# A change to a kernel

A Trainium2 kernel in Tile for eight cores. Each change is traced through the code before it is run; then its result is given, and at the end why.

## The inputs

From the reference program:

~~~python
kernel_name = 'mk_conv_seq_d2_conv_nchw256_b52492'
def setup_float32(seed: int = 0):
    np.random.seed(seed)
    _w = jnp.asarray
    def _rec_inputs():
        import jax
        import jax.numpy as jnp
        _gk = jax.random.key(0)
        x = -0.0005207 + 1.001 * jax.random.normal(jax.random.fold_in(_gk, 1), (2, 256, 64, 64), jnp.float32)
        return x
    x = _rec_inputs()
    def _L0_conv_setup():
        import jax, jax.numpy as jnp
        import numpy as np
        C = 256
        NUM_HEADS = 4
        REDUCTION = 4
        RED = C // REDUCTION
        HEAD_DIM = RED // NUM_HEADS
        SCALE = HEAD_DIM ** (-0.5)
        LN_EPS = 1e-05
        key = jax.random.key(0)
        ks = jax.random.split(key, 9)
        B, H, W = (2, 64, 64)
        x = jax.random.normal(ks[0], (B, C, H, W), dtype=jnp.float32)
        norm_w = jnp.ones((C,), jnp.float32)
        norm_b = jnp.zeros((C,), jnp.float32)
        qkv_w = jax.random.normal(ks[1], (3 * RED, C), jnp.float32) * C ** (-0.5)
        out_w = jax.random.normal(ks[2], (C, RED), jnp.float32) * RED ** (-0.5)
        conv1_w = jax.random.normal(ks[3], (C // 2, C), jnp.float32) * C ** (-0.5)
        conv1_b = jax.random.normal(ks[4], (C // 2,), jnp.float32) * 0.01
        conv2_w = jax.random.normal(ks[5], (1, C // 2), jnp.float32) * (C // 2) ** (-0.5)
        conv2_b = jax.random.normal(ks[6], (1,), jnp.float32) * 0.01
        gamma = jnp.ones((1,), jnp.float32) * 0.5
        return {'x': x, 'norm_w': norm_w, 'norm_b': norm_b, 'qkv_w': qkv_w, 'out_w': out_w, 'conv1_w': conv1_w, 'conv1_b': conv1_b, 'conv2_w': conv2_w, 'conv2_b': conv2_b, 'gamma': gamma}
    _L0_conv_all = _L0_conv_setup()
    _L0_conv_in = {k: v for k, v in _L0_conv_all.items() if k in ('norm_w', 'norm_b', 'qkv_w', 'out_w', 'conv1_w', 'conv1_b', 'conv2_w', 'conv2_b', 'gamma', )}
    del _L0_conv_all
    def _L1_conv_setup():
        import jax, jax.numpy as jnp
        import numpy as np
        HEADS = 4
        key = jax.random.key(0)
        ks = jax.random.split(key, 5)
        return {'x': jax.random.normal(ks[0], (2, 256, 64, 64), dtype=jnp.float32), 'w_qkv': jax.random.normal(ks[1], (768, 256), dtype=jnp.float32) * 0.02, 'b_qkv': jax.random.normal(ks[2], (768,), dtype=jnp.float32) * 0.02, 'w_out': jax.random.normal(ks[3], (256, 256), dtype=jnp.float32) * 0.02, 'b_out': jax.random.normal(ks[4], (256,), dtype=jnp.float32) * 0.02}
    _L1_conv_all = _L1_conv_setup()
    _L1_conv_in = {k: v for k, v in _L1_conv_all.items() if k in ('w_qkv', 'b_qkv', 'w_out', 'b_out', )}
    del _L1_conv_all
    return {
        "x": x,
        "L0_conv_norm_w": _L0_conv_in["norm_w"],
        "L0_conv_norm_b": _L0_conv_in["norm_b"],
        "L0_conv_qkv_w": _L0_conv_in["qkv_w"],
        "L0_conv_out_w": _L0_conv_in["out_w"],
        "L0_conv_conv1_w": _L0_conv_in["conv1_w"],
        "L0_conv_conv1_b": _L0_conv_in["conv1_b"],
        "L0_conv_conv2_w": _L0_conv_in["conv2_w"],
        "L0_conv_conv2_b": _L0_conv_in["conv2_b"],
        "L0_conv_gamma": _L0_conv_in["gamma"],
        "L1_conv_w_qkv": _L1_conv_in["w_qkv"],
        "L1_conv_b_qkv": _L1_conv_in["b_qkv"],
        "L1_conv_w_out": _L1_conv_in["w_out"],
        "L1_conv_b_out": _L1_conv_in["b_out"],
    }
def setup_inputs():
    return {k: jnp.asarray(v).astype(jnp.bfloat16) for k, v in setup_float32(0).items()}
~~~

## The kernel

This version passes the check below.

~~~python
from concourse import bass, mybir
from concourse.dve_ops import TENSOR_TENSOR_REDUCE
from concourse.masks import make_identity
from concourse.kernels.custom_comms.mesh import tile_mesh_allgather_device
BF = mybir.dt.bfloat16
F32 = mybir.dt.float32
ACT = mybir.ActivationFunctionType
ALU = mybir.AluOpType
AX = mybir.AxisListType
GROUPS = [list(range(8))]
class InOrder:
    def __init__(self, tc, engine):
        self._tc, self._engine = tc, engine
    def __getattr__(self, name):
        f = getattr(self._engine, name)
        def call(*a, **k):
            return self._tc.keep_in_program_order(f(*a, **k))
        return call
def input_shard_spec():
    return {}
def kernel(tc, ins, outs):
    nc = tc.nc
    x = ins["x"][:, :, :, :]
    out = outs[0][:, :, :, :]
    xr = x.rearrange("b (j p) h w -> b p j (h w)", p=128)
    outr = out.rearrange("b (j p) h w -> b p j (h w)", p=128)
    with (
        tc.sbuf_pool(name="const", bufs=1) as cp,
        tc.sbuf_pool(name="work", bufs=2) as wp,
        tc.psum_pool(name="ps", bufs=2) as pp,
    ):
        pe, dve, act = InOrder(tc, nc.tensor), InOrder(tc, nc.vector), InOrder(tc, nc.scalar)
        pid = nc.sync.partition_id()
        nc.scalar.preload_act_table_set("exp_and_others")
        def misc(shape, dt, name):
            return pp.tile(shape, dt, name=name, tag="misc", bufs=2)
        xall = [cp.tile([128, 8, 2, 512], BF, name=f"xall{b}", tag="big", bufs=2) for b in range(2)]
        def load_chunk(b, j):
            off = ((pid + j) % 8) * 512 if j else pid * 512
            nc.sync.dma_start(out=xall[b][:, j, :, :], in_=xr[b, :, :, bass.ds(off, 512)])
        wq0 = cp.tile([96, 2, 256], BF, name="wq0")
        nc.scalar.dma_start(out=wq0[:], in_=ins["L0_conv_qkv_w"].rearrange("(t p) c -> p t c", p=96))
        nwb = cp.tile([96, 256], BF, name="nwb")
        nc.scalar.dma_start(out=nwb[:], in_=ins["L0_conv_norm_w"][:].partition_broadcast(96))
        nbb = cp.tile([96, 256], BF, name="nbb")
        nc.scalar.dma_start(out=nbb[:], in_=ins["L0_conv_norm_b"][:].partition_broadcast(96))
        for j in range(8):
            load_chunk(0, j)
        ident = cp.tile([128, 128], BF, name="ident")
        make_identity(nc, ident[:])
        mhalf = cp.tile([128, 4], F32, name="mhalf")
        nc.gpsimd.memset(mhalf[:], -0.5)
        ones = cp.tile([128, 1], BF, name="ones")
        nc.vector.memset(ones[:], 1.0 / 256)
        gam = cp.tile([128, 1], BF, name="gam")
        ow0 = cp.tile([128, 2, 64], BF, name="ow0")
        c1 = cp.tile([128, 256], BF, name="c1")
        b1 = cp.tile([128, 1], BF, name="b1")
        w2 = cp.tile([128, 1], BF, name="w2")
        b2 = cp.tile([128, 1], BF, name="b2")
        wqk = cp.tile([128, 3, 2, 256], BF, name="wqk")
        bq1 = cp.tile([128, 3, 2], BF, name="bq1")
        wo = cp.tile([128, 2, 4, 2, 64], BF, name="wo")
        bo = cp.tile([128, 2], BF, name="bo")
        def late_loads():
            ld = nc.sync.dma_start
            ld(out=gam[:], in_=ins["L0_conv_gamma"][:].partition_broadcast(128))
            ld(out=ow0[:], in_=ins["L0_conv_out_w"].rearrange("(t p) r -> p t r", p=128))
            ld(out=c1[:], in_=ins["L0_conv_conv1_w"][:, :])
            ld(out=b1[:], in_=ins["L0_conv_conv1_b"][:].unsqueeze(1))
            ld(out=w2[:], in_=ins["L0_conv_conv2_w"].rearrange("a o -> o a"))
            ld(out=b2[:], in_=ins["L0_conv_conv2_b"][:].partition_broadcast(128))
            wsrc = ins["L1_conv_w_qkv"].rearrange("(q e s d) c -> e d s q c", q=2, e=2, s=3)
            bsrc = ins["L1_conv_b_qkv"].rearrange("(q e s d) -> e d s q", q=2, e=2, s=3)
            for e in range(2):
                for s in range(3):
                    ld(out=wqk[64 * e:64 * e + 64, s], in_=wsrc[e, :, s])
                    ld(out=bq1[64 * e:64 * e + 64, s, :], in_=bsrc[e, :, s, :])
            for dup in range(2):
                for t in range(2):
                    ld(out=wo[:, t, :, dup, :], in_=ins["L1_conv_w_out"][128 * t:128 * t + 128, :].rearrange("p (h r) -> p h r", h=4))
            ld(out=bo[:], in_=ins["L1_conv_b_out"].rearrange("(t p) -> p t", p=128))
        w1 = cp.tile([96, 2, 256], F32, name="w1")
        wm = cp.tile([96, 2], F32, name="wm")
        wc = cp.tile([96, 2, 256], BF, name="wc")
        wT = cp.tile([128, 2, 257], BF, name="wT")
        wTk = wT[:, :, 0:128].rearrange("p t (h e) -> p t h e", h=4)
        dve.memset(wT[:, :, 0:193], 0.0)
        dve.memset(wT[:, :, 192:193], 1.0 / 256)
        kT = [cp.tile([128, 8, 512], BF, name=f"kT{b}") for b in range(2)]
        v0 = [cp.tile([128, 32, 4, 17], BF, name=f"v0{b}") for b in range(2)]
        qT = [cp.tile([128, 512], BF, name=f"qT{b}") for b in range(2)]
        rst = [cp.tile([128, 32], F32, name=f"rst{b}") for b in range(2)]
        stg = cp.tile([128, 4, 4, 32], BF, name="stg")
        padm = cp.tile([96, 4, 32], BF, name="padm")
        dve.memset(stg[:], 0.0)
        dve.memset(padm[:], 0.0)
        for b in range(2):
            dve.memset(v0[b][:, :, :, 16:17], 0.25)
        for t in range(2):
            dve.custom_op(TENSOR_TENSOR_REDUCE, out=w1[:, t, :], in0=wq0[:, t, :], in1=nwb[:], s0=0.0, s1=1.0, accum_out=wm[:, t:t + 1])
        dve.tensor_scalar_mul(wm[:], wm[:], 1.0 / 256)
        for t in range(2):
            dve.tensor_scalar(wc[:, t, :], w1[:, t, :], wm[:, t:t + 1], None, op0=ALU.subtract)
        xsq00 = wp.tile([128, 2, 512], BF, name="xsq", bufs=1)
        act.activation(xsq00[:], xall[0][:, 0, :, :], ACT.Square)
        pt = misc([128, 2, 192], BF, "pt")
        for ct in range(2):
            for t in range(2):
                pe.transpose(pt[:, ct, 96 * t:96 * t + 96], wc[:, t, 128 * ct:128 * ct + 128], ident[:96, :96])
        dve.tensor_copy(wT[:, :, 128:192], pt[:, :, 128:192])
        act.copy(wT[:, :, 193:257], pt[:, :, 0:64])
        dve.tensor_copy(wTk[:, :, :, 0:16], pt[:, :, 64:128].rearrange("p t (h d) -> p t h d", h=4))
        bcol = cp.tile([96, 2], F32, name="bcol")
        bcolb = cp.tile([96, 2], BF, name="bcolb")
        bqc = cp.tile([128, 1], F32, name="bqc")
        brow = cp.tile([128, 64], F32, name="brow")
        def bias_q():
            for t in range(2):
                dve.custom_op(TENSOR_TENSOR_REDUCE, out=w1[:, t, :], in0=wq0[:, t, :], in1=nbb[:], s0=0.0, s1=1.0, accum_out=bcol[:, t:t + 1])
            dve.tensor_copy(bcolb[:], bcol[:])
            dve.tensor_copy(padm[0:64, :, 0:16], ident[0:64, 0:64].rearrange("p (h d) -> p h d", h=4))
            pb = pp.tile([128, 1], F32, name="pbq", tag="acc", bufs=2)
            pe.matmul(pb[:], padm[:].rearrange("p h e -> p (h e)"), bcolb[:, 0:1], start=True, stop=True)
            dve.tensor_copy(bqc[:], pb[:])
        def bias_v():
            bb = cp.tile([96, 128], BF, name="bb")
            dve.tensor_copy(bb[:], bcol[:, 1:2].to_broadcast([96, 128]))
            pb = misc([128, 96], F32, "pb")
            pe.matmul(pb[:], bb[:], ident[:96, :96], start=True, stop=True)
            dve.tensor_copy(brow[:], pb[:, 32:96])
        def chunk_k(b, j, xsq=None, tag="misc"):
            xc = xall[b][:, j, :, :]
            if xsq is None:
                xsq = wp.tile([128, 2, 512], BF, name="xsq", bufs=1)
                dve.tensor_mul(xsq[:], xc, xc)
            pk = pp.tile([128, 512], F32, name="pk0", tag=tag, bufs=2)
            for ct in range(2):
                pe.matmul(pk[:], wT[:, ct, 0:128], xc[:, ct, :], start=(ct == 0), stop=(ct == 1))
            dve.tensor_copy(kT[b][:, j, :], pk[:])
            return xsq
        def chunk_v(b, j, xsq):
            xc = xall[b][:, j, :, :]
            pst = misc([128, 4, 66], F32, "pst")
            for blk in range(4):
                sl = slice(128 * blk, 128 * blk + 128)
                for ct in range(2):
                    pe.matmul(pst[:, blk, 65:66], xsq[:, ct, sl], wT[:, ct, 192:193], start=(ct == 0), stop=(ct == 1))
                for ct in range(2):
                    pe.matmul(pst[:, blk, 0:65], xc[:, ct, sl], wT[:, ct, 128:193], start=(ct == 0), stop=(ct == 1))
            sx = wp.tile([128, 4], F32, name="sx")
            dve.tensor_copy(sx[:], pst[:, :, 64])
            msq = wp.tile([128, 4], F32, name="msq")
            dve.scalar_tensor_tensor(msq[:], sx[:], 16.0, sx[:], op0=ALU.mult, op1=ALU.mult)
            var = wp.tile([128, 4], F32, name="var")
            dve.scalar_tensor_tensor(var[:], pst[:, :, 65], 16.0, msq[:], op0=ALU.mult, op1=ALU.subtract)
            dve.tensor_scalar(var[:], var[:], 0.0, 16e-5, op0=ALU.max, op1=ALU.add)
            nc.gpsimd.tensor_tensor(rst[b][:, 4 * j:4 * j + 4], var[:], mhalf[:], op=ALU.pow)
            return pst
        def rb(b, j):
            return rst[b][:, 4 * j:4 * j + 4].unsqueeze(2).unsqueeze(3).to_broadcast([128, 4, 4, 16])
        def chunk_ve(b, j, pst):
            dve.tensor_mul(v0[b][:, 4 * j:4 * j + 4, :, 0:16], pst[:, :, 0:64].rearrange("p k (h d) -> p k h d", h=4), rb(b, j))
        def q_mm(b):
            pq = misc([128, 4, 64], F32, "pq0")
            xc = xall[b][:, 0, :, :]
            for blk in range(4):
                for ct in range(2):
                    pe.matmul(pq[:, blk, :], xc[:, ct, 128 * blk:128 * blk + 128], wT[:, ct, 193:257], start=(ct == 0), stop=(ct == 1))
            return pq
        def q_fin(b, pq):
            dve.tensor_mul(stg[:, :, :, 0:16], pq[:].rearrange("p k (h d) -> p k h d", h=4), rb(b, 0))
            ptq = misc([128, 512], BF, "ptq")
            for blk in range(4):
                pe.transpose(ptq[:, 128 * blk:128 * blk + 128], stg[:, blk, :, :].rearrange("p h d -> p (h d)"), ident[:])
            dve.tensor_scalar(qT[b][:], ptq[:], 4.0, bqc[:, 0:1], op0=ALU.mult, op1=ALU.add)
        o0 = {}
        acc0 = {}
        def s_l0(b, mt, hp):
            s = pp.tile([128, 2, 512], F32, name="s", tag="s", bufs=2)
            for e in range(2):
                r = slice(32 * (2 * hp + e), 32 * (2 * hp + e) + 32)
                pe.matmul(s[:, e, :], kT[b][r, mt // 4, 128 * (mt % 4):128 * (mt % 4) + 128],
                                 qT[b][r, :], start=True, stop=True, **({"tile_position": (96, 0)} if r.start == 96 else {}))
            return s
        def exp_(s, scale):
            p = wp.tile([128, 2, 512], BF, name="p", tag="p", bufs=4)
            act.activation(p[:], s[:], ACT.Exp, scale=scale)
            return p
        def av_l0(b, mt, hp, p):
            if mt == 0 and hp == 0:
                acc0[b] = pp.tile([128, 4, 4, 17], F32, name="acc0", tag="acc", bufs=2)
            acc = acc0[b]
            for e in range(2):
                h = 2 * hp + e
                for blk in range(4):
                    pe.matmul(acc[:, blk, h, :], p[:, e, 128 * blk:128 * blk + 128], v0[b][:, mt, h, :],
                                     start=(mt == 0 and h == 0 and blk == 0), stop=(mt == 31), skip_group_check=True)
            if mt == 31 and hp == 1:
                rs = wp.tile([128, 4, 4], F32, name="rs0")
                dve.reciprocal(rs[:], acc[:, :, :, 16])
                on = wp.tile([128, 4, 4, 16], F32, name="on0")
                dve.tensor_mul(on[:], acc[:, :, :, 0:16], rs[:].unsqueeze(3).to_broadcast([128, 4, 4, 16]))
                o0[b] = on
        def transpose_into(dst_fn, blocks):
            for i in range(0, len(blocks), 4):
                g = blocks[i:i + 4]
                pt = misc([128, 4, 128], BF, "ptw")
                for k, src in enumerate(g):
                    pe.transpose(pt[:, k, :], src, ident[:])
                dst_fn(i, len(g), pt)
        owT = cp.tile([64, 2, 128], BF, name="owT")
        c1T = cp.tile([128, 2, 128], BF, name="c1T")
        wqT = cp.tile([128, 3, 2, 2, 128], BF, name="wqT")
        woT = cp.tile([128, 4, 2, 128], BF, name="woT")
        bvrow = cp.tile([128, 256], F32, name="bvrow")
        def later_weights():
            dve.tensor_scalar_mul(ow0[:], ow0[:], gam[:, 0:1])
            pt = misc([64, 2, 128], BF, "pto")
            for t in range(2):
                pe.transpose(pt[:, t, :], ow0[:, t, :], ident[:])
            dve.tensor_copy(owT[:], pt[:])
            def cpc(i, n, pt):
                dve.tensor_copy(c1T[:], pt[:, 0:2, :])
            transpose_into(cpc, [c1[:, 128 * t:128 * t + 128] for t in range(2)])
        def later_weights2():
            wf = wqT[:].rearrange("p s q t o -> p (s q t) o")
            def cpq(i, n, pt):
                dve.tensor_copy(wf[:, i:i + n, :], pt[:, 0:n, :])
            transpose_into(cpq, [wqk[:, s, q, 128 * t:128 * t + 128] for s in range(3) for q in range(2) for t in range(2)])
            wof = woT[:].rearrange("p h t c -> p (h t) c")
            def cpo(i, n, pt):
                dve.tensor_copy(wof[:, i:i + n, :], pt[:, 0:n, :])
            transpose_into(cpo, [wo[:, t, h, :, :].rearrange("p e r -> p (e r)") for h in range(4) for t in range(2)])
            bvb = cp.tile([128, 2, 128], BF, name="bvb")
            dve.tensor_copy(bvb[:], bq1[:, 2, :].unsqueeze(2).to_broadcast([128, 2, 128]))
            pbv = misc([128, 256], F32, "pbv")
            for q in range(2):
                pe.matmul(pbv[:, 128 * q:128 * q + 128], bvb[:, q, :], ident[:], start=True, stop=True)
            dve.tensor_copy(bvrow[:], pbv[:])
        dyn = {}
        def dyn_proj(b):
            pd = misc([128, 512], F32, "pd")
            for ct in range(2):
                pe.matmul(pd[:], c1T[:, ct, :], xall[b][:, 0, ct, :], start=(ct == 0), stop=(ct == 1))
            d1 = wp.tile([128, 512], BF, name="d1")
            dve.tensor_scalar(d1[:], pd[:], b1[:, 0:1], 0.0, op0=ALU.add, op1=ALU.max)
            pdy = misc([128, 4], F32, "pdy")
            for blk in range(4):
                pe.matmul(pdy[:, blk:blk + 1], d1[:, 128 * blk:128 * blk + 128], w2[:], start=True, stop=True)
            dy = wp.tile([128, 4], F32, name="dy")
            dve.tensor_scalar(dy[:], pdy[:], b2[:, 0:1], None, op0=ALU.add)
            dyn[b] = dy
        x1 = [cp.tile([128, 2, 512], BF, name=f"x1{b}") for b in range(2)]
        q1 = [cp.tile([128, 2, 512], BF, name=f"q1{b}") for b in range(2)]
        pay = [cp.tile([128, 2064], BF, name=f"pay{b}") for b in range(2)]
        qs = [cp.tile([128, 8, 2, 8, 8], BF, name=f"qs{b}") for b in range(2)]
        qr = [cp.tile([128, 8, 2, 8, 8], BF, name=f"qr{b}") for b in range(2)]
        gat = [cp.tile([128, 8, 2064], BF, name=f"gat{b}") for b in range(2)]
        def l1_init(b):
            nc.gpsimd.memset(pay[b][:, 1024:2064].rearrange("p (k h d) -> p k h d", k=4, h=4)[:, :, :, 64:65], 1.0)
        def l0_out(b):
            ob = wp.tile([128, 4, 64], BF, name="ob")
            on = o0[b][:].rearrange("p k h d -> p k (h d)")
            dve.tensor_add(on, on, brow[:].unsqueeze(1).to_broadcast([128, 4, 64]))
            dve.tensor_mul(ob[:], on, dyn[b][:].unsqueeze(2).to_broadcast([128, 4, 64]))
            pt = misc([64, 512], BF, "pto0")
            for blk in range(4):
                pe.transpose(pt[:, 128 * blk:128 * blk + 128], ob[:, blk, :], ident[:])
            oT = wp.tile([64, 512], BF, name="oT0")
            dve.tensor_copy(oT[:], pt[:])
            for t in range(2):
                px = misc([128, 512], F32, "px")
                pe.matmul(px[:], owT[:, t, :], oT[:], start=True, stop=False)
                pe.matmul(px[:], ident[:], xall[b][:, 0, t, :], start=False, stop=True)
                th = wp.tile([128, 512], F32, name="th", bufs=1)
                act.activation(th[:], px[:], ACT.Tanh, scale=0.5)
                dve.tensor_scalar(x1[b][:, t, :], th[:], 0.5, 0.5, op0=ALU.mult, op1=ALU.add)
        def l1_proj(b):
            for q in range(2):
                pk = misc([128, 512], F32, "pk")
                for ct in range(2):
                    pe.matmul(pk[:], wqT[:, 1, q, ct, :], x1[b][:, ct, :], start=(ct == 0), stop=(ct == 1))
                dve.tensor_copy(pay[b][:, 512 * q:512 * q + 512], pk[:])
            wv = wqT[:, 2]
            pv4 = pay[b][:, 1024:2064].rearrange("p (k h d) -> p k h d", k=4, h=4)
            for k2 in range(2):
                pv = misc([128, 2, 256], F32, "pv")
                for kk in range(2):
                    blk = 2 * k2 + kk
                    for ct in range(2):
                        pe.matmul(pv[:, kk, :].rearrange("p (q o) -> p q o", q=2), x1[b][:, ct, 128 * blk:128 * blk + 128],
                                         wv[:, :, ct, :], start=(ct == 0), stop=(ct == 1))
                dve.tensor_add(pv4[:, 2 * k2:2 * k2 + 2, :, 0:64], pv[:].rearrange("p k (h d) -> p k h d", h=4),
                                     bvrow[:].rearrange("p (h d) -> p h d", h=4).unsqueeze(1).to_broadcast([128, 2, 4, 64]))
            for q in range(2):
                pq = misc([128, 512], F32, "pq")
                for ct in range(2):
                    pe.matmul(pq[:], wqT[:, 0, q, ct, :], x1[b][:, ct, :], start=(ct == 0), stop=(ct == 1))
                dve.tensor_scalar(qs[b][:, :, q, :, :].rearrange("p S i o -> p o S i"),
                                        pq[:].rearrange("p (o S i) -> p o S i", o=8, S=8), bq1[:, 0, q:q + 1], None, op0=ALU.add)
            with tc.collective(replica_groups=GROUPS, shared_outs=[gat[b][:], qr[b][:]], sems=1) as cc:
                (recv,) = cc.sems
                i1 = cc.remote_dma_broadcast_einops(gat[b][:], pay[b][:], remote_sem=recv, repeat="R p f -> S p R f")
                i2 = cc.remote_dma_broadcast_einops(qr[b][:].rearrange("p R q i o -> p R (q i o)"), qs[b][:].rearrange("p S q i o -> p S (q i o)"),
                                                    remote_sem=recv, rearrange="R p S f -> S p R f")
                cc.wait_inc(recv, i1 + i2, acquire=[gat[b][:], qr[b][:]])
        def l1_recv(b):
            for q in range(2):
                dve.tensor_copy(q1[b][:, q, :].rearrange("p (i R o) -> p i R o", i=8, R=8),
                                      qr[b][:, :, q, :, :].rearrange("p R i o -> p i R o"))
        y = [cp.tile([128, 2, 512], BF, name=f"y{b}") for b in range(2)]
        yg = {}
        acc1 = {}
        ob1 = {}
        def s_l1(b, q, mt):
            r, blk = divmod(mt, 4)
            s = pp.tile([128, 2, 512], F32, name="s", tag="s", bufs=2)
            for e in range(2):
                w = slice(64 * e, 64 * e + 64)
                pe.matmul(s[:, e, :], gat[b][w, r, 512 * q + 128 * blk:512 * q + 128 * blk + 128],
                                 q1[b][w, q, :], start=True, stop=True)
            return s
        def av_l1(b, q, mt, p):
            r, blk = divmod(mt, 4)
            if mt == 0:
                acc1[b, q] = [pp.tile([128, 4, 65], F32, name="acc1", tag="acc", bufs=2) for e in range(2)]
                if q == 0:
                    ob1[b] = wp.tile([128, 4, 4, 64], BF, name="ob1", bufs=1)
            accs = acc1[b, q]
            for e in range(2):
                vo = 1024 + blk * 260 + (2 * q + e) * 65
                for nb in range(4):
                    pe.matmul(accs[e][:, nb, :], p[:, e, 128 * nb:128 * nb + 128], gat[b][:, r, vo:vo + 65],
                                     start=(mt == 0 and nb == 0), stop=(mt == 31), skip_group_check=True)
            if mt == 31:
                for e in range(2):
                    rs = wp.tile([128, 4], F32, name="rs1")
                    dve.reciprocal(rs[:], accs[e][:, :, 64])
                    dve.tensor_mul(ob1[b][:, 2 * q + e, :, :], accs[e][:, :, 0:64], rs[:].unsqueeze(2).to_broadcast([128, 4, 64]))
        def l1_out(b):
            ob = ob1[b]
            for t in range(2):
                for e in range(2):
                    py = misc([128, 4, 64], F32, "py")
                    for h in range(4):
                        pe.matmul(py[:], woT[64 * e:64 * e + 64, h, t, :], ob[64 * e:64 * e + 64, h, :, :],
                                         start=(h == 0), stop=(h == 3))
                    pos = lambda a: a[:, t, :].rearrange("p (k e d) -> p k e d", k=4, e=2)[:, :, e, :]
                    dve.scalar_tensor_tensor(pos(y[b]), py[:], bo[:, t:t + 1], pos(x1[b]), op0=ALU.add, op1=ALU.add)
            yg[b] = cp.tile([128, 8, 1024], BF, name=f"yg{b}", tag="big", bufs=2)
            tile_mesh_allgather_device(tc, yg[b][:], y[b][:].rearrange("p t n -> p (t n)"), "R p f -> S p R f", replica_groups=GROUPS)
            for t in range(2):
                nc.sync.dma_start(out=outr[b, :, t, :].rearrange("p (r n) -> p r n", r=8),
                                  in_=yg[b][:].rearrange("p r (t n) -> p r t n", t=2)[:, :, t, :])
        groups = []
        for b in range(2):
            for mt in range(32):
                for hp in range(2):
                    groups.append((lambda b=b, mt=mt, hp=hp: s_l0(b, mt, hp), lambda p, b=b, mt=mt, hp=hp: av_l0(b, mt, hp, p), rst[b][:, mt:mt + 1]))
        for b in range(2):
            for q in range(2):
                for mt in range(32):
                    groups.append((lambda b=b, q=q, mt=mt: s_l1(b, q, mt), lambda p, b=b, q=q, mt=mt: av_l1(b, q, mt, p), 0.125))
        fill = {}
        def at(g, *fs):
            fill.setdefault(g, []).extend(fs)
        pend = {}
        def chunk_at(g, b, j):
            def f1():
                pend["x", b, j] = chunk_k(b, j)
            def f2():
                pend["v", b, j] = chunk_v(b, j, pend.pop(("x", b, j)))
                if j == 0:
                    pend["q", b] = q_mm(b)
            def f3():
                chunk_ve(b, j, pend.pop(("v", b, j)))
                if j == 0:
                    q_fin(b, pend.pop(("q", b)))
            at(g, f1)
            at(g + 1, f2)
            at(g + 2, f3)
        for j in range(1, 8):
            chunk_at(8 * j - 8, 0, j)
        for j in range(8):
            chunk_at(8 * j + 4 if j < 7 else 57, 1, j)
        at(0, late_loads)
        for j in range(8):
            at(1, lambda j=j: load_chunk(1, j))
        at(39, bias_v)
        at(40, later_weights, lambda: dyn_proj(0))
        at(50, later_weights2)
        at(54, lambda: l1_init(0), lambda: l1_init(1))
        at(64, lambda: l0_out(0))
        at(66, lambda: l1_proj(0))
        at(90, lambda: dyn_proj(1))
        at(110, lambda: l1_recv(0))
        at(176, lambda: l1_recv(1))
        at(128, lambda: l0_out(1))
        at(130, lambda: l1_proj(1))
        at(193, lambda: l1_out(0))
        pst = chunk_v(0, 0, xsq00)
        pq = q_mm(0)
        chunk_k(0, 0, xsq00, "acc")
        bias_q()
        q_fin(0, pq)
        chunk_ve(0, 0, pst)
        N = len(groups)
        ss = {g: groups[g][0]() for g in range(2)}
        for g in range(N):
            p = exp_(ss.pop(g), groups[g][2])
            if g + 2 < N:
                ss[g + 2] = groups[g + 2][0]()
            groups[g][1](p)
            for f in fill.get(g, []):
                f()
        l1_out(1)
~~~

## The check

Each version is built for the chip and then run in the instruction-level simulator with its race detector on. The run must end, and the outputs must be finite and agree with the reference within bounds. A version can fail by a data race, a semaphore race, a deadlock, NaN or inf, wrong values, a read of memory that it has not written, or a refusal by the build. The simulator fills memory that was never written with NaN and refuses most reads of bytes that still belong to an earlier tile. Tile gives a tile its slot at its first write; tiles of one tag take their slots in the order in which the code first writes them, while other ready work may be reordered; a deadlock over slots is found when the kernel is built.

## Change 1, to the kernel above

~~~diff
--- before.py
+++ after.py
@@ -34,10 +34,13 @@
         nc.scalar.preload_act_table_set("exp_and_others")
         def misc(shape, dt, name):
             return pp.tile(shape, dt, name=name, tag="misc", bufs=2)
-        xall = [cp.tile([128, 8, 2, 512], BF, name=f"xall{b}", tag="big", bufs=2) for b in range(2)]
+        xall = cp.tile([128, 8, 2, 512], BF, name="xall")
+        xown = cp.tile([128, 2, 512], BF, name="xown")
+        def xch(b, j):
+            return xall[:, j, :, :] if b == 0 else xown[:]
         def load_chunk(b, j):
             off = ((pid + j) % 8) * 512 if j else pid * 512
-            nc.sync.dma_start(out=xall[b][:, j, :, :], in_=xr[b, :, :, bass.ds(off, 512)])
+            nc.sync.dma_start(out=xch(b, j), in_=xr[b, :, :, bass.ds(off, 512)])
         wq0 = cp.tile([96, 2, 256], BF, name="wq0")
         nc.scalar.dma_start(out=wq0[:], in_=ins["L0_conv_qkv_w"].rearrange("(t p) c -> p t c", p=96))
         nwb = cp.tile([96, 256], BF, name="nwb")
@@ -46,12 +49,16 @@
         nc.scalar.dma_start(out=nbb[:], in_=ins["L0_conv_norm_b"][:].partition_broadcast(96))
         for j in range(8):
             load_chunk(0, j)
+        load_chunk(1, 0)
         ident = cp.tile([128, 128], BF, name="ident")
         make_identity(nc, ident[:])
         mhalf = cp.tile([128, 4], F32, name="mhalf")
         nc.gpsimd.memset(mhalf[:], -0.5)
-        ones = cp.tile([128, 1], BF, name="ones")
-        nc.vector.memset(ones[:], 1.0 / 256)
+        zero = cp.tile([128, 512], BF, name="zero")
+        dve.memset(zero[:], 0.0)
+        pw = pp.tile([128, 2, 512], F32, name="s", tag="s", bufs=2)
+        for i in range(9):
+            pe.matmul(pw[:, i % 2, :], zero[:, 0:128], zero[:], start=True, stop=True)
         gam = cp.tile([128, 1], BF, name="gam")
         ow0 = cp.tile([128, 2, 64], BF, name="ow0")
         c1 = cp.tile([128, 256], BF, name="c1")
@@ -83,37 +90,48 @@
         w1 = cp.tile([96, 2, 256], F32, name="w1")
         wm = cp.tile([96, 2], F32, name="wm")
         wc = cp.tile([96, 2, 256], BF, name="wc")
-        wT = cp.tile([128, 2, 257], BF, name="wT")
-        wTk = wT[:, :, 0:128].rearrange("p t (h e) -> p t h e", h=4)
-        dve.memset(wT[:, :, 0:193], 0.0)
-        dve.memset(wT[:, :, 192:193], 1.0 / 256)
-        kT = [cp.tile([128, 8, 512], BF, name=f"kT{b}") for b in range(2)]
-        v0 = [cp.tile([128, 32, 4, 17], BF, name=f"v0{b}") for b in range(2)]
-        qT = [cp.tile([128, 512], BF, name=f"qT{b}") for b in range(2)]
-        rst = [cp.tile([128, 32], F32, name=f"rst{b}") for b in range(2)]
-        stg = cp.tile([128, 4, 4, 32], BF, name="stg")
+        wT = cp.tile([128, 2, 193], BF, name="wT")
+        dve.memset(wT[:, :, 128:129], 1.0 / 256)
+        kT0 = cp.tile([128, 8, 512], BF, name="kT0")
+        v00 = cp.tile([128, 32, 4, 17], BF, name="v00")
+        pay0 = cp.tile([128, 784], BF, name="kv1")
+        gat0 = cp.tile([128, 8, 784], BF, name="kv1g")
+        qT = [cp.tile([128, 2, 512], BF, name=f"qT{b}") for b in range(2)]
+        stg = [cp.tile([128, 4, 4, 32], BF, name=f"stg{i}") for i in range(2)]
         padm = cp.tile([96, 4, 32], BF, name="padm")
-        dve.memset(stg[:], 0.0)
+        hm = cp.tile([128, 2], F32, name="hm")
+        def kdst(b, j):
+            return kT0[:, j, :] if b == 0 else pay0[:, 0:512]
+        def vdst(b, j):
+            return v00[:, 4 * j:4 * j + 4, :, :] if b == 0 else pay0[:, 512:784].rearrange("p (k h d) -> p k h d", k=4, h=4)
+        def k_l0(b, mt):
+            i, k = divmod(mt, 4)
+            return kT0[:, i, 128 * k:128 * k + 128] if b == 0 else gat0[:, i, 128 * k:128 * k + 128]
+        def v_l0(b, mt, h):
+            i, k = divmod(mt, 4)
+            return v00[:, mt, h, :] if b == 0 else gat0[:, i, 512 + 68 * k + 17 * h:512 + 68 * k + 17 * h + 17]
+        for i in range(2):
+            dve.memset(stg[i][:], 0.0)
         dve.memset(padm[:], 0.0)
-        for b in range(2):
-            dve.memset(v0[b][:, :, :, 16:17], 0.25)
+        dve.memset(v00[:, :, :, 16:17], 0.25)
+        dve.memset(vdst(1, 0)[:, :, :, 16:17], 0.25)
+        dve.tensor_reduce(hm[:], ident[:].rearrange("p (a e d) -> p e a d", a=2, e=2), axis=AX.XY, op=ALU.add)
         for t in range(2):
             dve.custom_op(TENSOR_TENSOR_REDUCE, out=w1[:, t, :], in0=wq0[:, t, :], in1=nwb[:], s0=0.0, s1=1.0, accum_out=wm[:, t:t + 1])
         dve.tensor_scalar_mul(wm[:], wm[:], 1.0 / 256)
         for t in range(2):
             dve.tensor_scalar(wc[:, t, :], w1[:, t, :], wm[:, t:t + 1], None, op0=ALU.subtract)
         xsq00 = wp.tile([128, 2, 512], BF, name="xsq", bufs=1)
-        act.activation(xsq00[:], xall[0][:, 0, :, :], ACT.Square)
+        act.activation(xsq00[:], xch(0, 0), ACT.Square)
         pt = misc([128, 2, 192], BF, "pt")
         for ct in range(2):
             for t in range(2):
                 pe.transpose(pt[:, ct, 96 * t:96 * t + 96], wc[:, t, 128 * ct:128 * ct + 128], ident[:96, :96])
-        dve.tensor_copy(wT[:, :, 128:192], pt[:, :, 128:192])
-        act.copy(wT[:, :, 193:257], pt[:, :, 0:64])
-        dve.tensor_copy(wTk[:, :, :, 0:16], pt[:, :, 64:128].rearrange("p t (h d) -> p t h d", h=4))
+        dve.tensor_copy(wT[:, :, 0:128], pt[:, :, 64:192])
+        act.copy(wT[:, :, 129:193], pt[:, :, 0:64])
         bcol = cp.tile([96, 2], F32, name="bcol")
         bcolb = cp.tile([96, 2], BF, name="bcolb")
-        bqc = cp.tile([128, 1], F32, name="bqc")
+        bqc = cp.tile([128, 2], F32, name="bqc")
         brow = cp.tile([128, 64], F32, name="brow")
         def bias_q():
             for t in range(2):
@@ -122,66 +140,94 @@
             dve.tensor_copy(padm[0:64, :, 0:16], ident[0:64, 0:64].rearrange("p (h d) -> p h d", h=4))
             pb = pp.tile([128, 1], F32, name="pbq", tag="acc", bufs=2)
             pe.matmul(pb[:], padm[:].rearrange("p h e -> p (h e)"), bcolb[:, 0:1], start=True, stop=True)
-            dve.tensor_copy(bqc[:], pb[:])
+            dve.tensor_scalar(bqc[:], hm[:], pb[:, 0:1], None, op0=ALU.mult)
+            dve.tensor_scalar_mul(hm[:], hm[:], 4.0)
         def bias_v():
             bb = cp.tile([96, 128], BF, name="bb")
             dve.tensor_copy(bb[:], bcol[:, 1:2].to_broadcast([96, 128]))
             pb = misc([128, 96], F32, "pb")
             pe.matmul(pb[:], bb[:], ident[:96, :96], start=True, stop=True)
             dve.tensor_copy(brow[:], pb[:, 32:96])
-        def chunk_k(b, j, xsq=None, tag="misc"):
-            xc = xall[b][:, j, :, :]
-            if xsq is None:
+        def chunk_gen(b, j, xsq=None):
+            first = xsq is not None
+            xc = xch(b, j)
+            if not first:
                 xsq = wp.tile([128, 2, 512], BF, name="xsq", bufs=1)
                 dve.tensor_mul(xsq[:], xc, xc)
-            pk = pp.tile([128, 512], F32, name="pk0", tag=tag, bufs=2)
-            for ct in range(2):
-                pe.matmul(pk[:], wT[:, ct, 0:128], xc[:, ct, :], start=(ct == 0), stop=(ct == 1))
-            dve.tensor_copy(kT[b][:, j, :], pk[:])
-            return xsq
-        def chunk_v(b, j, xsq):
-            xc = xall[b][:, j, :, :]
-            pst = misc([128, 4, 66], F32, "pst")
+            if j == 0:
+                pq = pp.tile([128, 4, 64], F32, name="pq0", tag="acc" if first else "misc", bufs=2)
+                for blk in range(4):
+                    for ct in range(2):
+                        pe.matmul(pq[:, blk, :], xc[:, ct, 128 * blk:128 * blk + 128], wT[:, ct, 129:193], start=(ct == 0), stop=(ct == 1))
+                if not first:
+                    sq = wp.tile([128, 4, 64], F32, name="sq", bufs=1)
+                    dve.tensor_copy(sq[:], pq[:])
+                    pq = sq
+            yield
+            pkv = misc([128, 4, 128], F32, "pkv")
             for blk in range(4):
-                sl = slice(128 * blk, 128 * blk + 128)
                 for ct in range(2):
-                    pe.matmul(pst[:, blk, 65:66], xsq[:, ct, sl], wT[:, ct, 192:193], start=(ct == 0), stop=(ct == 1))
-                for ct in range(2):
-                    pe.matmul(pst[:, blk, 0:65], xc[:, ct, sl], wT[:, ct, 128:193], start=(ct == 0), stop=(ct == 1))
+                    pe.matmul(pkv[:, blk, :], xc[:, ct, 128 * blk:128 * blk + 128], wT[:, ct, 0:128], start=(ct == 0), stop=(ct == 1))
+                if blk == 1:
+                    yield
+            yield
+            pst = misc([128, 4, 2], F32, "pst")
+            for i, src in enumerate((xc, xsq)):
+                for blk in range(4):
+                    for ct in range(2):
+                        pe.matmul(pst[:, blk, i:i + 1], src[:, ct, 128 * blk:128 * blk + 128], wT[:, ct, 128:129], start=(ct == 0), stop=(ct == 1))
             sx = wp.tile([128, 4], F32, name="sx")
-            dve.tensor_copy(sx[:], pst[:, :, 64])
+            dve.tensor_copy(sx[:], pst[:, :, 0])
             msq = wp.tile([128, 4], F32, name="msq")
             dve.scalar_tensor_tensor(msq[:], sx[:], 16.0, sx[:], op0=ALU.mult, op1=ALU.mult)
             var = wp.tile([128, 4], F32, name="var")
-            dve.scalar_tensor_tensor(var[:], pst[:, :, 65], 16.0, msq[:], op0=ALU.mult, op1=ALU.subtract)
+            dve.scalar_tensor_tensor(var[:], pst[:, :, 1], 16.0, msq[:], op0=ALU.mult, op1=ALU.subtract)
             dve.tensor_scalar(var[:], var[:], 0.0, 16e-5, op0=ALU.max, op1=ALU.add)
-            nc.gpsimd.tensor_tensor(rst[b][:, 4 * j:4 * j + 4], var[:], mhalf[:], op=ALU.pow)
-            return pst
-        def rb(b, j):
-            return rst[b][:, 4 * j:4 * j + 4].unsqueeze(2).unsqueeze(3).to_broadcast([128, 4, 4, 16])
-        def chunk_ve(b, j, pst):
-            dve.tensor_mul(v0[b][:, 4 * j:4 * j + 4, :, 0:16], pst[:, :, 0:64].rearrange("p k (h d) -> p k h d", h=4), rb(b, j))
-        def q_mm(b):
-            pq = misc([128, 4, 64], F32, "pq0")
-            xc = xall[b][:, 0, :, :]
-            for blk in range(4):
-                for ct in range(2):
-                    pe.matmul(pq[:, blk, :], xc[:, ct, 128 * blk:128 * blk + 128], wT[:, ct, 193:257], start=(ct == 0), stop=(ct == 1))
-            return pq
-        def q_fin(b, pq):
-            dve.tensor_mul(stg[:, :, :, 0:16], pq[:].rearrange("p k (h d) -> p k h d", h=4), rb(b, 0))
-            ptq = misc([128, 512], BF, "ptq")
-            for blk in range(4):
-                pe.transpose(ptq[:, 128 * blk:128 * blk + 128], stg[:, blk, :, :].rearrange("p h d -> p (h d)"), ident[:])
-            dve.tensor_scalar(qT[b][:], ptq[:], 4.0, bqc[:, 0:1], op0=ALU.mult, op1=ALU.add)
+            rst = wp.tile([128, 4], F32, name="rst")
+            nc.gpsimd.tensor_tensor(rst[:], var[:], mhalf[:], op=ALU.pow)
+            rb = rst[:].unsqueeze(2).unsqueeze(3).to_broadcast([128, 4, 4, 16])
+            yield
+            def staged(i, src):
+                dve.tensor_mul(stg[i][:, :, :, 0:16], src.rearrange("p k (h d) -> p k h d", h=4), rb)
+            def turned(i):
+                pt = misc([128, 512], BF, "ptk") if i or not first else pp.tile([128, 512], BF, name="ptk", tag="acc", bufs=2)
+                for blk in range(4):
+                    pe.transpose(pt[:, 128 * blk:128 * blk + 128], stg[i][:, blk, :, :].rearrange("p h d -> p (h d)"), ident[:])
+                return pt
+            def masked(pt, e):
+                dve.tensor_scalar(qT[b][:, e, :], pt[:], hm[:, e:e + 1], bqc[:, e:e + 1], op0=ALU.mult, op1=ALU.add)
+            if first:
+                bias_q()
+            if j == 0:
+                staged(0, pq[:])
+                ptq = turned(0)
+            staged(1, pkv[:, :, 0:64])
+            if first:
+                masked(ptq, 0)
+            else:
+                dve.tensor_mul(vdst(b, j)[:, :, :, 0:16], pkv[:, :, 64:128].rearrange("p k (h d) -> p k h d", h=4), rb)
+            yield
+            ptk = turned(1)
+            dve.tensor_copy(kdst(b, j), ptk[:])
+            if first:
+                masked(ptq, 1)
+                dve.tensor_mul(vdst(b, j)[:, :, :, 0:16], pkv[:, :, 64:128].rearrange("p k (h d) -> p k h d", h=4), rb)
+            elif j == 0:
+                yield
+                masked(ptq, 0)
+                masked(ptq, 1)
+        def share0():
+            with tc.collective(replica_groups=GROUPS, shared_outs=[gat0[:]], sems=1) as cc:
+                (recv,) = cc.sems
+                n = cc.remote_dma_broadcast_einops(gat0[:], pay0[:], remote_sem=recv, repeat="R p f -> S p R f")
+                cc.wait_inc(recv, n, acquire=[gat0[:]])
         o0 = {}
         acc0 = {}
         def s_l0(b, mt, hp):
             s = pp.tile([128, 2, 512], F32, name="s", tag="s", bufs=2)
             for e in range(2):
-                r = slice(32 * (2 * hp + e), 32 * (2 * hp + e) + 32)
-                pe.matmul(s[:, e, :], kT[b][r, mt // 4, 128 * (mt % 4):128 * (mt % 4) + 128],
-                                 qT[b][r, :], start=True, stop=True, **({"tile_position": (96, 0)} if r.start == 96 else {}))
+                r = slice(64 * e, 64 * e + 64)
+                pe.matmul(s[:, e, :], k_l0(b, mt)[r, :], qT[b][r, hp, :], start=True, stop=True)
             return s
         def exp_(s, scale):
             p = wp.tile([128, 2, 512], BF, name="p", tag="p", bufs=4)
@@ -192,59 +238,60 @@
                 acc0[b] = pp.tile([128, 4, 4, 17], F32, name="acc0", tag="acc", bufs=2)
             acc = acc0[b]
             for e in range(2):
-                h = 2 * hp + e
+                h = 2 * e + hp
                 for blk in range(4):
-                    pe.matmul(acc[:, blk, h, :], p[:, e, 128 * blk:128 * blk + 128], v0[b][:, mt, h, :],
-                                     start=(mt == 0 and h == 0 and blk == 0), stop=(mt == 31), skip_group_check=True)
+                    pe.matmul(acc[:, blk, h, :], p[:, e, 128 * blk:128 * blk + 128], v_l0(b, mt, h),
+                                     start=(mt == 0 and hp == 0 and e == 0 and blk == 0), stop=(mt == 31), skip_group_check=True)
             if mt == 31 and hp == 1:
                 rs = wp.tile([128, 4, 4], F32, name="rs0")
                 dve.reciprocal(rs[:], acc[:, :, :, 16])
                 on = wp.tile([128, 4, 4, 16], F32, name="on0")
                 dve.tensor_mul(on[:], acc[:, :, :, 0:16], rs[:].unsqueeze(3).to_broadcast([128, 4, 4, 16]))
                 o0[b] = on
-        def transpose_into(dst_fn, blocks):
-            for i in range(0, len(blocks), 4):
-                g = blocks[i:i + 4]
-                pt = misc([128, 4, 128], BF, "ptw")
-                for k, src in enumerate(g):
-                    pe.transpose(pt[:, k, :], src, ident[:])
-                dst_fn(i, len(g), pt)
         owT = cp.tile([64, 2, 128], BF, name="owT")
         c1T = cp.tile([128, 2, 128], BF, name="c1T")
         wqT = cp.tile([128, 3, 2, 2, 128], BF, name="wqT")
         woT = cp.tile([128, 4, 2, 128], BF, name="woT")
         bvrow = cp.tile([128, 256], F32, name="bvrow")
-        def later_weights():
+        def weights_gen():
             dve.tensor_scalar_mul(ow0[:], ow0[:], gam[:, 0:1])
+            yield
+            jobs = []
             pt = misc([64, 2, 128], BF, "pto")
             for t in range(2):
                 pe.transpose(pt[:, t, :], ow0[:, t, :], ident[:])
             dve.tensor_copy(owT[:], pt[:])
-            def cpc(i, n, pt):
-                dve.tensor_copy(c1T[:], pt[:, 0:2, :])
-            transpose_into(cpc, [c1[:, 128 * t:128 * t + 128] for t in range(2)])
-        def later_weights2():
+            yield
             wf = wqT[:].rearrange("p s q t o -> p (s q t) o")
-            def cpq(i, n, pt):
-                dve.tensor_copy(wf[:, i:i + n, :], pt[:, 0:n, :])
-            transpose_into(cpq, [wqk[:, s, q, 128 * t:128 * t + 128] for s in range(3) for q in range(2) for t in range(2)])
             wof = woT[:].rearrange("p h t c -> p (h t) c")
-            def cpo(i, n, pt):
-                dve.tensor_copy(wof[:, i:i + n, :], pt[:, 0:n, :])
-            transpose_into(cpo, [wo[:, t, h, :, :].rearrange("p e r -> p (e r)") for h in range(4) for t in range(2)])
+            jobs.append((c1T[:], [c1[:, 128 * t:128 * t + 128] for t in range(2)]))
+            for sq in range(6):
+                jobs.append((wf[:, 2 * sq:2 * sq + 2, :], [wqk[:, sq // 2, sq % 2, 128 * t:128 * t + 128] for t in range(2)]))
+            for h in range(4):
+                jobs.append((wof[:, 2 * h:2 * h + 2, :], [wo[:, t, h, :, :].rearrange("p e r -> p (e r)") for t in range(2)]))
+            for dst, srcs in jobs:
+                pt = misc([128, 2, 128], BF, "ptw")
+                for k, src in enumerate(srcs):
+                    pe.transpose(pt[:, k, :], src, ident[:])
+                dve.tensor_copy(dst, pt[:])
+                yield
             bvb = cp.tile([128, 2, 128], BF, name="bvb")
             dve.tensor_copy(bvb[:], bq1[:, 2, :].unsqueeze(2).to_broadcast([128, 2, 128]))
+            yield
             pbv = misc([128, 256], F32, "pbv")
             for q in range(2):
                 pe.matmul(pbv[:, 128 * q:128 * q + 128], bvb[:, q, :], ident[:], start=True, stop=True)
             dve.tensor_copy(bvrow[:], pbv[:])
+            yield
+            bias_v()
         dyn = {}
-        def dyn_proj(b):
+        def dyn_gen(b):
             pd = misc([128, 512], F32, "pd")
             for ct in range(2):
-                pe.matmul(pd[:], c1T[:, ct, :], xall[b][:, 0, ct, :], start=(ct == 0), stop=(ct == 1))
-            d1 = wp.tile([128, 512], BF, name="d1")
+                pe.matmul(pd[:], c1T[:, ct, :], xch(b, 0)[:, ct, :], start=(ct == 0), stop=(ct == 1))
+            d1 = wp.tile([128, 512], BF, name="d1", bufs=1)
             dve.tensor_scalar(d1[:], pd[:], b1[:, 0:1], 0.0, op0=ALU.add, op1=ALU.max)
+            yield
             pdy = misc([128, 4], F32, "pdy")
             for blk in range(4):
                 pe.matmul(pdy[:, blk:blk + 1], d1[:, 128 * blk:128 * blk + 128], w2[:], start=True, stop=True)
@@ -264,24 +311,28 @@
             on = o0[b][:].rearrange("p k h d -> p k (h d)")
             dve.tensor_add(on, on, brow[:].unsqueeze(1).to_broadcast([128, 4, 64]))
             dve.tensor_mul(ob[:], on, dyn[b][:].unsqueeze(2).to_broadcast([128, 4, 64]))
+            yield
             pt = misc([64, 512], BF, "pto0")
             for blk in range(4):
                 pe.transpose(pt[:, 128 * blk:128 * blk + 128], ob[:, blk, :], ident[:])
             oT = wp.tile([64, 512], BF, name="oT0")
             dve.tensor_copy(oT[:], pt[:])
+            yield
             for t in range(2):
                 px = misc([128, 512], F32, "px")
                 pe.matmul(px[:], owT[:, t, :], oT[:], start=True, stop=False)
-                pe.matmul(px[:], ident[:], xall[b][:, 0, t, :], start=False, stop=True)
+                pe.matmul(px[:], ident[:], xch(b, 0)[:, t, :], start=False, stop=True)
                 th = wp.tile([128, 512], F32, name="th", bufs=1)
                 act.activation(th[:], px[:], ACT.Tanh, scale=0.5)
                 dve.tensor_scalar(x1[b][:, t, :], th[:], 0.5, 0.5, op0=ALU.mult, op1=ALU.add)
+                yield
         def l1_proj(b):
             for q in range(2):
                 pk = misc([128, 512], F32, "pk")
                 for ct in range(2):
                     pe.matmul(pk[:], wqT[:, 1, q, ct, :], x1[b][:, ct, :], start=(ct == 0), stop=(ct == 1))
                 dve.tensor_copy(pay[b][:, 512 * q:512 * q + 512], pk[:])
+                yield
             wv = wqT[:, 2]
             pv4 = pay[b][:, 1024:2064].rearrange("p (k h d) -> p k h d", k=4, h=4)
             for k2 in range(2):
@@ -293,12 +344,14 @@
                                          wv[:, :, ct, :], start=(ct == 0), stop=(ct == 1))
                 dve.tensor_add(pv4[:, 2 * k2:2 * k2 + 2, :, 0:64], pv[:].rearrange("p k (h d) -> p k h d", h=4),
                                      bvrow[:].rearrange("p (h d) -> p h d", h=4).unsqueeze(1).to_broadcast([128, 2, 4, 64]))
+                yield
             for q in range(2):
                 pq = misc([128, 512], F32, "pq")
                 for ct in range(2):
                     pe.matmul(pq[:], wqT[:, 0, q, ct, :], x1[b][:, ct, :], start=(ct == 0), stop=(ct == 1))
                 dve.tensor_scalar(qs[b][:, :, q, :, :].rearrange("p S i o -> p o S i"),
                                         pq[:].rearrange("p (o S i) -> p o S i", o=8, S=8), bq1[:, 0, q:q + 1], None, op0=ALU.add)
+                yield
             with tc.collective(replica_groups=GROUPS, shared_outs=[gat[b][:], qr[b][:]], sems=1) as cc:
                 (recv,) = cc.sems
                 i1 = cc.remote_dma_broadcast_einops(gat[b][:], pay[b][:], remote_sem=recv, repeat="R p f -> S p R f")
@@ -348,7 +401,7 @@
                                          start=(h == 0), stop=(h == 3))
                     pos = lambda a: a[:, t, :].rearrange("p (k e d) -> p k e d", k=4, e=2)[:, :, e, :]
                     dve.scalar_tensor_tensor(pos(y[b]), py[:], bo[:, t:t + 1], pos(x1[b]), op0=ALU.add, op1=ALU.add)
-            yg[b] = cp.tile([128, 8, 1024], BF, name=f"yg{b}", tag="big", bufs=2)
+            yg[b] = cp.tile([128, 8, 1024], BF, name="yg")
             tile_mesh_allgather_device(tc, yg[b][:], y[b][:].rearrange("p t n -> p (t n)"), "R p f -> S p R f", replica_groups=GROUPS)
             for t in range(2):
                 nc.sync.dma_start(out=outr[b, :, t, :].rearrange("p (r n) -> p r n", r=8),
@@ -357,54 +410,40 @@
         for b in range(2):
             for mt in range(32):
                 for hp in range(2):
-                    groups.append((lambda b=b, mt=mt, hp=hp: s_l0(b, mt, hp), lambda p, b=b, mt=mt, hp=hp: av_l0(b, mt, hp, p), rst[b][:, mt:mt + 1]))
+                    groups.append((lambda b=b, mt=mt, hp=hp: s_l0(b, mt, hp), lambda p, b=b, mt=mt, hp=hp: av_l0(b, mt, hp, p), 1.0))
         for b in range(2):
             for q in range(2):
                 for mt in range(32):
                     groups.append((lambda b=b, q=q, mt=mt: s_l1(b, q, mt), lambda p, b=b, q=q, mt=mt: av_l1(b, q, mt, p), 0.125))
         fill = {}
-        def at(g, *fs):
-            fill.setdefault(g, []).extend(fs)
-        pend = {}
-        def chunk_at(g, b, j):
-            def f1():
-                pend["x", b, j] = chunk_k(b, j)
-            def f2():
-                pend["v", b, j] = chunk_v(b, j, pend.pop(("x", b, j)))
-                if j == 0:
-                    pend["q", b] = q_mm(b)
-            def f3():
-                chunk_ve(b, j, pend.pop(("v", b, j)))
-                if j == 0:
-                    q_fin(b, pend.pop(("q", b)))
-            at(g, f1)
-            at(g + 1, f2)
-            at(g + 2, f3)
+        def at(g, f):
+            fill.setdefault(g, []).append(f)
+        def spread(g, gen, step=1):
+            def piece(g):
+                def f():
+                    if next(gen, at) is not at:
+                        fill.setdefault(g + step, []).insert(0, piece(g + step))
+                return f
+            at(g, piece(g))
+        def chain(*gens):
+            for gen in gens:
+                yield from gen
+                yield
         for j in range(1, 8):
-            chunk_at(8 * j - 8, 0, j)
-        for j in range(8):
-            chunk_at(8 * j + 4 if j < 7 else 57, 1, j)
+            spread(max(0, 8 * j - 9), chunk_gen(0, j))
         at(0, late_loads)
-        for j in range(8):
-            at(1, lambda j=j: load_chunk(1, j))
-        at(39, bias_v)
-        at(40, later_weights, lambda: dyn_proj(0))
-        at(50, later_weights2)
-        at(54, lambda: l1_init(0), lambda: l1_init(1))
-        at(64, lambda: l0_out(0))
-        at(66, lambda: l1_proj(0))
-        at(90, lambda: dyn_proj(1))
+        spread(18, chunk_gen(1, 0))
+        at(26, share0)
+        spread(27, chain(weights_gen(), dyn_gen(0)), 2)
+        spread(84, chain(dyn_gen(1)))
+        for b in range(2):
+            at(60 + 64 * b, lambda b=b: l1_init(b))
+            spread(67 + 64 * b, chain(l0_out(b), l1_proj(b)))
         at(110, lambda: l1_recv(0))
         at(176, lambda: l1_recv(1))
-        at(128, lambda: l0_out(1))
-        at(130, lambda: l1_proj(1))
         at(193, lambda: l1_out(0))
-        pst = chunk_v(0, 0, xsq00)
-        pq = q_mm(0)
-        chunk_k(0, 0, xsq00, "acc")
-        bias_q()
-        q_fin(0, pq)
-        chunk_ve(0, 0, pst)
+        for _ in chunk_gen(0, 0, xsq00):
+            pass
         N = len(groups)
         ss = {g: groups[g][0]() for g in range(2)}
         for g in range(N):
~~~

### Trace

1. Hunks in order.
- `xall` becomes one tile. `xown` [128,2,512] holds batch 1's own chunk, and `load_chunk(1, 0)` moves up.
- `ones` goes. `zero` and `pw` (tag "s") arrive, with nine warm-up matmuls.
- `wT` shrinks to 193 columns. `kT0`, `v00`, `pay0`, `gat0`, a two-plane `qT`, two `stg` tiles and the mask `hm` arrive.
- `bias_q` forms a masked `bqc` and scales `hm` by 4.
- `chunk_gen` replaces `chunk_k`, `chunk_v`, `chunk_ve`, `q_mm` and `q_fin`. Tags are misc and acc.
- `share0` gathers `pay0` into `gat0`.
- `s_l0` and `av_l0` use 64-row tiles and h = 2e+hp.
- The weight, dyn, l0_out and l1_proj code becomes generators.
- `yg` becomes one name in a bufs=1 pool.
- The exp scale becomes 1.0, and the schedule uses `spread` and `chain`.

2. `wT` columns. `pt` holds q in 0:64, k in 64:128 and v in 128:192. The copies place k,v in `wT[:, :, 0:128]` and q in `129:193`, and the memset fills 128. Together they cover 0..192, so every column that is read has been written. `chunk_gen` reads 0:128, 128:129 and 129:193, which match.

3. Does the mask select the right head? `ident` columns split as (a e d) = (2,2,32), and `axis=AX.XY` sums a and d. So `hm[p, e]` is 1 when head p//32 has parity e. `s_l0` with e takes rows 64e..64e+63, which are heads 2e and 2e+1, and `qT[b][r, hp, :]` keeps parity hp. The surviving head is 2e+hp, and `h = 2 * e + hp` in `av_l0` agrees. Padding rows are zero in `stg`, and zero in `bqc` because `padm` is zero there.

4. Scales. `rst` is (16·var+16e-5)^-0.5, a quarter of the reciprocal deviation. Query: `hm` is multiplied by 4 inside `bias_q`, after `bqc` is formed from the unscaled `hm`, so `masked` gives 4·(q·rst)+bias, as before. Key: `staged(1, ...)` applies rst to k, so the factor formerly passed as the exp scale now sits in k and `1.0` is right. V keeps rst against the 0.25 column.

5. Is `tensor_scalar(bqc[:], hm[:], pb[:, 0:1], ...)` legal with its scalar in PSUM? The Trainium skill, on PSUM, limits VectorE to one PSUM tensor input and says pointer scalars do not count. Here the tensor input is in SBUF, and the scalar is fp32 on 128 partitions.

6. PSUM slots in the first chunk. Tag acc: `pq0`, `pbq`, then `ptk` (as `ptq`). The third needs one of their slots released, `pbq`'s by the `bqc` ops or `pq0`'s by `staged(0, pq[:])`, which also writes the `stg[0]` it reads. That DVE op follows the `bqc` ops, which need only the `pb` matmul, and PE issues that matmul ahead of the `ptq` transposes. So there is no cycle. Tag misc: `pt`, `pkv`, `pst`, `ptk`. `pst` takes `pt`'s slot after the weight copies. `ptk` takes `pst`'s slot after `var`, while `pkv` keeps the other until the final `tensor_mul`. `acc0[0]` then reuses `pq0`'s slot.

7. Slots where generators overlap. Chunk (0,3) runs at groups 15–20, (1,0) at 18–24 and (0,4) at 23–28. Pieces go in by `insert(0, ...)`, so order alternates.
- At 18: `pst` of chunk 3, then `pq0` of (1,0) in its slot, copied to `sq` and freed.
- At 19: (1,0) runs first and its `pkv` takes that slot. Then chunk 3 reads out its own `pkv`.
- At 20: chunk 3's `ptk` takes the freed slot and is copied out.
- At 21: `pst` of (1,0).
- At 22: `ptq` takes the `pst` slot, and `vdst` frees `pkv`.
- At 23: `ptk` of (1,0) takes the `pkv` slot and is freed by the copy to `pay0`.
- At 24: chunk 4's `pkv` takes that slot while `ptq` is live, then `masked` frees `ptq`.
Never more than two are live. The single `xsq` buffer is last read by chunk 3 at 18 before (1,0) rewrites it, and by (1,0) at 21 before chunk 4 writes at 23. `stg[1]` is written at 19, 22 and 27, and transposed at 20, 23 and 28.

8. Weight pieces run at odd groups from 27. Each takes one misc tile and empties it in the same piece, so with a live `pkv` the count stays at two. `bias_v` lands at 57 and `dyn_gen(0)` at 59 and 61. `l0_out(0)` begins at 67 and `o0[0]` is set at 63, so `brow`, `dyn[0]` and `o0[0]` all exist. `dyn_gen(1)` at 84 and 85 precedes `l0_out(1)` at 131.

9. Is a key chunk written before its score? Chunk j starts at 8j-9 and takes six pieces, ending at 8j-4. Group 8j's scores are issued in iteration 8j-2. For j=1 it runs 0..5 against 6, for j=4 23..28 against 30, and for j=7 47..52 against 54.

10. Batch 1 K/V. `pay0[:, 0:512]` is filled by `ptk` at 23, and 512:784 by `vdst` plus the 0.25 memset: 4·4·17 = 272. `share0` at 26 therefore reads written bytes. `v_l0` indexes 512+68k+17h, whose last end is 512+204+51+17 = 784. `gat0` is acquired by `wait_inc(recv, n, acquire=[gat0[:]])`, and its first reader is issued in iteration 62. Rank order replaces rotated order for K and V alike, so the softmax sum is unaffected.

11. Accumulation. `acc0` starts only at mt=0, hp=0, e=0, blk=0. The skill's PSUM page says one `first_mm` clears the bits of the bank in the quadrants it writes, so the other heads overwrite first and add later. In `pst` and `pkv` each two-step group closes before the next start, and later starts clear bits, not data. The two 64-row tiles in `s_l0` write separate banks, s[:,0] and s[:,1].

12. `pw` is written by PE only, from a memset `zero`, and never read. It occupies one "s" slot and is free after the ninth matmul. Could the shared `yg` slot block? `yg[1]` is first written in `l1_out(1)` after the loop, when `yg[0]` needs only its output DMAs, issued in `l1_out(0)` at 193. No reader of `yg[0]` depends on `yg[1]`. How the all-gather helper signals peers is not printed.

13. `spread` stops when `next(gen, at)` returns `at`; bare yields give None, so pieces continue, and insertion is into a later group's list. `l1_proj(0)` ends in its collective at 78, before `l1_recv(0)` at 110; `l1_proj(1)` at 142, before 176. `l1_init` at 60 and 124 precedes both. SBUF grows by about 7 KiB, to roughly 185 KiB of 208.

14. Weighing: no fault was followed to a failure. The riskiest new access is the remote fill of `gat0` read by batch 1's scores, closed by `acquire=[gat0[:]]`; next is misc slot sharing at 18–24, closed by the counts in step 7. The forecast is a pass, with residual doubt on unprinted builder rules.

Verdict before the run: it passes the check (chance of passing: 83 in 100).

### Result

The version passed the check.

## Why change 1 passed

A near version deadlocked:

~~~text
concourse.bass_interp.DeadlockException: Deadlock detected!
Tile gat0_206 (needed by I-1847, InstRemoteDMABroadcastHostgenTriggerAnt from kernel.py::355) is waiting for a slot of tag 'gat0' (without tag= or offset=, a tile's tag is its name) of pool 'const' (bufs=1); all of that tag's slots are held by gat0_160.
If the tiles on a line above must be live at the same time, raise bufs= for their tag or give some of them another tag.
Core 0, ins I-1849, InstRemoteDMABroadcastHostgenTriggerAnt from kernel.py::357 deadlocked waiting for instruction I-1847, InstRemoteDMABroadcastHostgenTriggerAnt from kernel.py::355 to complete in instruction I-1849
[cut]
~~~

From that version to this one:

~~~diff
--- before.py
+++ after.py
@@ -95,6 +95,6 @@
         kT0 = cp.tile([128, 8, 512], BF, name="kT0")
         v00 = cp.tile([128, 32, 4, 17], BF, name="v00")
-        pay0 = cp.tile([128, 784], BF, name="pay0")
-        gat0 = cp.tile([128, 8, 784], BF, name="gat0")
+        pay0 = cp.tile([128, 784], BF, name="kv1")
+        gat0 = cp.tile([128, 8, 784], BF, name="kv1g")
         qT = [cp.tile([128, 2, 512], BF, name=f"qT{b}") for b in range(2)]
         stg = [cp.tile([128, 4, 4, 32], BF, name=f"stg{i}") for i in range(2)]
~~~

A tile's tag defaults to its name, as the message says, and pool `const` has `bufs=1`. The layer-1 lists already build `name=f"pay{b}"` and `name=f"gat{b}"` in that pool, so b=0 uses the tags `pay0` and `gat0`. This version's batch-1 gather tiles are named `kv1` and `kv1g`, which no printed tile repeats, so each has its own slot.

The near version named them `pay0` and `gat0`. Its message says gat0_206, needed by a broadcast, waits for the only `gat0` slot, held by gat0_160. Only two printed tiles take that name: the waiting one is layer 1's `gat[0]`, sent by `l1_proj(0)` at group 78, and the holder is the layer-0 gather, first written by `share0` at 26.

The held slot cannot drain, by the printed order. At g=126 the loop issues `groups[g + 2][0]()`, which is `s_l1(0, 0, 0)` reading `gat[0]`, before `groups[g][1](p)`, whose `v_l0` still reads the layer-0 gather. `pe` is kept in program order. So the scores need the new tile, and the old tile's last readers, at 126 and 127, stand behind them. The shared `pay0` would likely drain by itself: `share0` at 26 precedes `l1_init` at 60 (not run alone). The deciding rule is the tag rule, given by the message.

On a chip. No chip run of this version is shown, and a pass in the simulator leaves that open.

The trace in hindsight. The pass was forecast, and step 10 closed the order of writes before reads for the new gather. Apart from the shared `yg` of steps 1 and 12, the trace compared no tile names within `const`, so the hazard that broke the near version was not examined; step 14 named the remote fill and misc sharing as riskiest instead.

Step 13, "roughly 185 KiB of 208", is false: the printed tiles add up to about 201 KiB, leaving about 7. Step 8, "Each takes one misc tile", is false: the pieces at 27 (`tensor_scalar_mul`) and 53 (`bvb`) take none; its count of two still holds.

Step 12 left the all-gather helper open because it is not printed; the run shows it completes in the simulator with one `yg` slot.

To carry over. When a change adds a tile to a `bufs=1` pool, compare its tag (without `tag=` or `offset=`, its name) with every other tag there, f-strings expanded: a repeated tag whose tiles do not pass a larger `bufs=` shares the one slot, and deadlocks if the old tile's last reader is ordered behind a reader of the new one.
